# Regrouping and renaming the never-awaited marker semaphores of the many-head attention phase

A Trainium2 kernel in raw Bass, reviewed for correctness before it was run.

## The reference

~~~python
import numpy as np
import jax
import jax.numpy as jnp
def _softmax(x, axis=-1):
    return jax.nn.softmax(x, axis=axis)
def _gelu(x):
    return jax.nn.gelu(x, approximate=True)
def _silu(x):
    return jax.nn.silu(x)
def _sigmoid(x):
    return jax.nn.sigmoid(x)
def _layernorm(x, axis=-1, eps=1e-05):
    m = jnp.mean(x, axis=axis, keepdims=True)
    v = jnp.var(x, axis=axis, keepdims=True)
    return (x - m) / jnp.sqrt(v + eps)
def _scatter_add(tgt, idx, src, axis=0):
    return tgt.at[idx].add(src)
def _segment_sum(src, seg, n):
    return jax.ops.segment_sum(src, seg, n)
kernel_name = 'mk_xattn_ffn_d2_seqx_r8_aed0cd'
def setup_inputs(seed: int=0):
    np.random.seed(seed)
    _w = jnp.asarray
    def _rec_inputs():
        import jax
        import jax.numpy as jnp
        _rk = jax.random.key(seed)
        x = 0.0002417 + 0.9998 * jax.random.normal(jax.random.fold_in(_rk, 1), (1, 1024, 128), jnp.float32)
        _lenS = 1024 - jax.random.randint(jax.random.fold_in(_rk, 7), (1,), 0, max(1, 1024 // 4) + 1, jnp.int32)
        _lenS2 = 6404 - jax.random.randint(jax.random.fold_in(_rk, 8), (1,), 0, max(1, 6404 // 4) + 1, jnp.int32)
        _ctx_1024P = jax.random.normal(jax.random.fold_in(_rk, 11), (1, 16, 128), jnp.float32)
        _ctx_1024c = jax.random.dirichlet(jax.random.fold_in(_rk, 511), 0.3 * jnp.ones((16,), jnp.float32), (1, 6404))
        _ctx_1024t = jnp.einsum('bsk,bkd->bsd', _ctx_1024c, _ctx_1024P)
        _ctx_1024t = _ctx_1024t * jax.lax.rsqrt(jnp.mean(jnp.square(_ctx_1024t)) + 1e-12) * 0.953939
        ctx_1024 = 7.22013e-05 + 1.00017 * (_ctx_1024t + 0.3 * jax.random.normal(jax.random.fold_in(_rk, 611), (1, 6404, 128), jnp.float32))
        return (x, ctx_1024)
    x, ctx_1024 = _rec_inputs()
    def _L0_xattn_setup():
        import jax, jax.numpy as jnp
        import numpy as np
        D_MODEL = 128
        B, S = (4, 256)
        key = jax.random.key(seed)
        ks = jax.random.split(key, 10)
        s = 1.0 / np.sqrt(D_MODEL)
        return {'k': jax.random.normal(ks[0], (B, S, D_MODEL), jnp.float32), 'v': jax.random.normal(ks[1], (B, S, D_MODEL), jnp.float32), 'q': jax.random.normal(ks[2], (B, S, D_MODEL), jnp.float32), 'Wk': jax.random.normal(ks[3], (D_MODEL, D_MODEL), jnp.float32) * s, 'Wv': jax.random.normal(ks[4], (D_MODEL, D_MODEL), jnp.float32) * s, 'bv': jnp.zeros((D_MODEL,), jnp.float32), 'Wq': jax.random.normal(ks[5], (D_MODEL, D_MODEL), jnp.float32) * s, 'bq': jnp.zeros((D_MODEL,), jnp.float32), 'Wo': jax.random.normal(ks[6], (D_MODEL, D_MODEL), jnp.float32) * s, 'bo': jnp.zeros((D_MODEL,), jnp.float32)}
    _L0_xattn_all = _L0_xattn_setup()
    _L0_xattn_in = {k: v for k, v in _L0_xattn_all.items() if k in ('Wk', 'Wv', 'bv', 'Wq', 'bq', 'Wo', 'bo')}
    del _L0_xattn_all
    def _L0_ffn_setup():
        import jax, jax.numpy as jnp
        import numpy as np
        N_EXP = 8
        TOP_K = 2
        CAP_FACTOR = 1.25
        NEG_INF = -1000000000.0
        def _moe_forward(x, w_g, c_fc, c_proj):
            B, T, D = x.shape
            N = B * T
            xf = x.reshape(N, D)
            logits = xf @ w_g
            topv, topi = jax.lax.top_k(logits, TOP_K)
            full = jnp.full_like(logits, NEG_INF)
            full = full.at[jnp.arange(N)[:, None], topi].set(topv)
            probs = jax.nn.softmax(full, axis=-1)
            capacity = int(TOP_K * CAP_FACTOR * N / N_EXP)
            capacity += capacity % 2
            mask = jax.nn.one_hot(jnp.swapaxes(topi, 0, 1), N_EXP, dtype=jnp.int32)
            rank = jnp.cumsum(mask.reshape(TOP_K * N, N_EXP), axis=0).reshape(TOP_K, N, N_EXP) - 1
            mask = mask * (rank < capacity)
            rank_sel = jnp.sum(mask * rank, axis=-1)
            wts = jnp.sum(mask * probs[None], axis=-1)
            cb = jnp.zeros((N, N_EXP, capacity), x.dtype)
            tok = jnp.arange(N)
            for k in range(TOP_K):
                cb = cb.at[tok, topi[:, k], rank_sel[k]].add(wts[k])
            sec_mask = (cb != 0).astype(x.dtype)
            exp_batches = jnp.einsum('nec,nd->ecd', sec_mask, xf)
            h = jax.nn.gelu(jnp.einsum('ecd,edh->ech', exp_batches, c_fc), approximate=False)
            exp_out = jnp.einsum('ech,ehd->ecd', h, c_proj)
            out = jnp.einsum('nec,ecd->nd', cb, exp_out)
            return out.reshape(B, T, D)
        key = jax.random.key(seed)
        k1, k2, k3, k4 = jax.random.split(key, 4)
        B, T, D = (4, 64, 128)
        H = 4 * D
        x = jax.random.normal(k1, (B, T, D), jnp.float32)
        w_g = jax.random.normal(k2, (D, N_EXP), jnp.float32) * 0.02
        c_fc = jax.random.normal(k3, (N_EXP, D, H), jnp.float32) * 0.02
        c_proj = jax.random.normal(k4, (N_EXP, H, D), jnp.float32) * 0.02
        return {'x': x, 'w_g': w_g, 'c_fc': c_fc, 'c_proj': c_proj}
    _L0_ffn_all = _L0_ffn_setup()
    _L0_ffn_in = {k: v for k, v in _L0_ffn_all.items() if k in ('w_g', 'c_fc', 'c_proj')}
    del _L0_ffn_all
    def _L1_xattn_setup():
        import jax, jax.numpy as jnp
        import numpy as np
        DIM = 128
        NUM_HEADS = 16
        DIM_HEAD = 64
        INNER = NUM_HEADS * DIM_HEAD
        SCALE = DIM_HEAD ** (-0.5)
        def _layernorm(x, gamma, beta, eps=1e-05):
            mu = jnp.mean(x, axis=-1, keepdims=True)
            var = jnp.mean(jnp.square(x - mu), axis=-1, keepdims=True)
            return (x - mu) * jax.lax.rsqrt(var + eps) * gamma + beta
        key = jax.random.key(seed)
        ks = jax.random.split(key, 8)
        B, SQ, SK = (2, 256, 512)
        x = jax.random.normal(ks[0], (B, SQ, DIM), dtype=jnp.float32)
        context = jax.random.normal(ks[1], (B, SK, DIM), dtype=jnp.float32)
        ln_gamma = jnp.ones((DIM,), jnp.float32)
        ln_beta = jnp.zeros((DIM,), jnp.float32)
        w_q = jax.random.normal(ks[2], (DIM, INNER), dtype=jnp.float32) / np.sqrt(DIM)
        w_kv = jax.random.normal(ks[3], (DIM, 2 * INNER), dtype=jnp.float32) / np.sqrt(DIM)
        w_out = jax.random.normal(ks[4], (INNER, DIM), dtype=jnp.float32) / np.sqrt(INNER)
        b_out = jnp.zeros((DIM,), jnp.float32)
        gate = jnp.array([0.5], jnp.float32)
        return {'x': x, 'context': context, 'ln_gamma': ln_gamma, 'ln_beta': ln_beta, 'w_q': w_q, 'w_kv': w_kv, 'w_out': w_out, 'b_out': b_out, 'gate': gate}
    _L1_xattn_all = _L1_xattn_setup()
    _L1_xattn_in = {k: v for k, v in _L1_xattn_all.items() if k in ('ln_gamma', 'ln_beta', 'w_q', 'w_kv', 'w_out', 'b_out', 'gate')}
    del _L1_xattn_all
    def _L1_ffn_setup():
        import jax, jax.numpy as jnp
        import numpy as np
        EMB = 128
        FF = 4 * EMB
        def _ternary(w):
            scale = jnp.maximum(jnp.mean(jnp.abs(w)), 1e-08)
            w_t = jnp.clip(jnp.round(w / scale), -1.0, 1.0)
            return w + jax.lax.stop_gradient(w_t - w)
        key = jax.random.key(seed)
        kx, k1, k2, kb1, kb2 = jax.random.split(key, 5)
        x = jax.random.normal(kx, (4, 256, EMB), dtype=jnp.float32)
        lim1 = 1.0 / np.sqrt(EMB)
        lim2 = 1.0 / np.sqrt(FF)
        W1 = jax.random.uniform(k1, (FF, EMB), jnp.float32, -lim1, lim1)
        b1 = jax.random.uniform(kb1, (FF,), jnp.float32, -lim1, lim1)
        W2 = jax.random.uniform(k2, (EMB, FF), jnp.float32, -lim2, lim2)
        b2 = jax.random.uniform(kb2, (EMB,), jnp.float32, -lim2, lim2)
        return {'x': x, 'W1': W1, 'b1': b1, 'W2': W2, 'b2': b2}
    _L1_ffn_all = _L1_ffn_setup()
    _L1_ffn_in = {k: v for k, v in _L1_ffn_all.items() if k in ('W1', 'b1', 'W2', 'b2')}
    del _L1_ffn_all
    return {'x': x, 'ctx_1024': ctx_1024, 'L0_xattn_Wk': _L0_xattn_in['Wk'], 'L0_xattn_Wv': _L0_xattn_in['Wv'], 'L0_xattn_bv': _L0_xattn_in['bv'], 'L0_xattn_Wq': _L0_xattn_in['Wq'], 'L0_xattn_bq': _L0_xattn_in['bq'], 'L0_xattn_Wo': _L0_xattn_in['Wo'], 'L0_xattn_bo': _L0_xattn_in['bo'], 'L0_ffn_w_g': _L0_ffn_in['w_g'], 'L0_ffn_c_fc': _L0_ffn_in['c_fc'], 'L0_ffn_c_proj': _L0_ffn_in['c_proj'], 'L1_xattn_ln_gamma': _L1_xattn_in['ln_gamma'], 'L1_xattn_ln_beta': _L1_xattn_in['ln_beta'], 'L1_xattn_w_q': _L1_xattn_in['w_q'], 'L1_xattn_w_kv': _L1_xattn_in['w_kv'], 'L1_xattn_w_out': _L1_xattn_in['w_out'], 'L1_xattn_b_out': _L1_xattn_in['b_out'], 'L1_xattn_gate': _L1_xattn_in['gate'], 'L1_ffn_W1': _L1_ffn_in['W1'], 'L1_ffn_b1': _L1_ffn_in['b1'], 'L1_ffn_W2': _L1_ffn_in['W2'], 'L1_ffn_b2': _L1_ffn_in['b2']}
def reference(x, ctx_1024, L0_xattn_Wk, L0_xattn_Wv, L0_xattn_bv, L0_xattn_Wq, L0_xattn_bq, L0_xattn_Wo, L0_xattn_bo, L0_ffn_w_g, L0_ffn_c_fc, L0_ffn_c_proj, L1_xattn_ln_gamma, L1_xattn_ln_beta, L1_xattn_w_q, L1_xattn_w_kv, L1_xattn_w_out, L1_xattn_b_out, L1_xattn_gate, L1_ffn_W1, L1_ffn_b1, L1_ffn_W2, L1_ffn_b2):
    import jax
    import jax.numpy as jnp
    def _L0_xattn_ref(k, v, q, Wk, Wv, bv, Wq, bq, Wo, bo):
        import jax, jax.numpy as jnp
        import numpy as np
        D_MODEL = 128
        B, S = (4, 256)
        kp = jnp.einsum('bsd,ed->bse', k, Wk)
        vp = jnp.einsum('bsd,ed->bse', v, Wv) + bv
        qp = jnp.einsum('bsd,ed->bse', q, Wq) + bq
        scale = 1.0 / jnp.sqrt(jnp.float32(kp.shape[-1]))
        scores = jnp.einsum('bqd,bkd->bqk', qp, kp) * scale
        probs = jax.nn.softmax(scores, axis=-1)
        ctx = jnp.einsum('bqk,bkd->bqd', probs, vp)
        return jnp.einsum('bqd,ed->bqe', ctx, Wo) + bo
    def _L0_ffn_ref(x, w_g, c_fc, c_proj):
        import jax, jax.numpy as jnp
        import numpy as np
        N_EXP = 8
        TOP_K = 2
        CAP_FACTOR = 1.25
        NEG_INF = -1000000000.0
        def _moe_forward(x, w_g, c_fc, c_proj):
            B, T, D = x.shape
            N = B * T
            xf = x.reshape(N, D)
            logits = xf @ w_g
            topv, topi = jax.lax.top_k(logits, TOP_K)
            full = jnp.full_like(logits, NEG_INF)
            full = full.at[jnp.arange(N)[:, None], topi].set(topv)
            probs = jax.nn.softmax(full, axis=-1)
            capacity = int(TOP_K * CAP_FACTOR * N / N_EXP)
            capacity += capacity % 2
            mask = jax.nn.one_hot(jnp.swapaxes(topi, 0, 1), N_EXP, dtype=jnp.int32)
            rank = jnp.cumsum(mask.reshape(TOP_K * N, N_EXP), axis=0).reshape(TOP_K, N, N_EXP) - 1
            mask = mask * (rank < capacity)
            rank_sel = jnp.sum(mask * rank, axis=-1)
            wts = jnp.sum(mask * probs[None], axis=-1)
            cb = jnp.zeros((N, N_EXP, capacity), x.dtype)
            tok = jnp.arange(N)
            for k in range(TOP_K):
                cb = cb.at[tok, topi[:, k], rank_sel[k]].add(wts[k])
            sec_mask = (cb != 0).astype(x.dtype)
            exp_batches = jnp.einsum('nec,nd->ecd', sec_mask, xf)
            h = jax.nn.gelu(jnp.einsum('ecd,edh->ech', exp_batches, c_fc), approximate=False)
            exp_out = jnp.einsum('ech,ehd->ecd', h, c_proj)
            out = jnp.einsum('nec,ecd->nd', cb, exp_out)
            return out.reshape(B, T, D)
        return _moe_forward(x, w_g, c_fc, c_proj)
    def _L1_xattn_ref(x, context, ln_gamma, ln_beta, w_q, w_kv, w_out, b_out, gate):
        import jax, jax.numpy as jnp
        import numpy as np
        DIM = 128
        NUM_HEADS = 16
        DIM_HEAD = 64
        INNER = NUM_HEADS * DIM_HEAD
        SCALE = DIM_HEAD ** (-0.5)
        def _layernorm(x, gamma, beta, eps=1e-05):
            mu = jnp.mean(x, axis=-1, keepdims=True)
            var = jnp.mean(jnp.square(x - mu), axis=-1, keepdims=True)
            return (x - mu) * jax.lax.rsqrt(var + eps) * gamma + beta
        B, SQ, _ = x.shape
        SK = context.shape[1]
        xn = _layernorm(x, ln_gamma, ln_beta)
        q = (xn @ w_q).reshape(B, SQ, NUM_HEADS, DIM_HEAD)
        kv = context @ w_kv
        k, v = jnp.split(kv, 2, axis=-1)
        k = k.reshape(B, SK, NUM_HEADS, DIM_HEAD)
        v = v.reshape(B, SK, NUM_HEADS, DIM_HEAD)
        scores = jnp.einsum('bqhd,bkhd->bhqk', q * SCALE, k)
        attn = jax.nn.softmax(scores, axis=-1)
        out = jnp.einsum('bhqk,bkhd->bqhd', attn, v).reshape(B, SQ, INNER)
        out = out @ w_out + b_out
        return out * jnp.tanh(gate[0])
    def _L1_ffn_ref(x, W1, b1, W2, b2):
        import jax, jax.numpy as jnp
        import numpy as np
        EMB = 128
        FF = 4 * EMB
        def _ternary(w):
            scale = jnp.maximum(jnp.mean(jnp.abs(w)), 1e-08)
            w_t = jnp.clip(jnp.round(w / scale), -1.0, 1.0)
            return w + jax.lax.stop_gradient(w_t - w)
        h = jnp.einsum('bsd,fd->bsf', x, _ternary(W1)) + b1
        h = jax.nn.gelu(h, approximate=False)
        out = jnp.einsum('bsf,df->bsd', h, _ternary(W2)) + b2
        return out
    x = x + _L0_xattn_ref(ctx_1024, ctx_1024, _layernorm(x, axis=-1), L0_xattn_Wk, L0_xattn_Wv, L0_xattn_bv, L0_xattn_Wq, L0_xattn_bq, L0_xattn_Wo, L0_xattn_bo)
    x = x + _L0_ffn_ref(_layernorm(x, axis=-1), L0_ffn_w_g, L0_ffn_c_fc, L0_ffn_c_proj)
    x = x + _L1_xattn_ref(_layernorm(x, axis=-1), ctx_1024, L1_xattn_ln_gamma, L1_xattn_ln_beta, L1_xattn_w_q, L1_xattn_w_kv, L1_xattn_w_out, L1_xattn_b_out, L1_xattn_gate)
    x = x + _L1_ffn_ref(_layernorm(x, axis=-1), L1_ffn_W1, L1_ffn_b1, L1_ffn_W2, L1_ffn_b2)
    return x
_drawn_inputs = setup_inputs
def setup_inputs(seed=0):
    import zlib
    import numpy as np
    out = dict(_drawn_inputs(seed))
    spreads = {'L0_xattn_bv': (0.0, 0.1),
     'L0_xattn_bq': (0.0, 0.337),
     'L0_xattn_bo': (0.0, 0.1),
     'L1_xattn_ln_gamma': (1.0, 0.6),
     'L1_xattn_ln_beta': (0.0, 0.8),
     'L1_xattn_b_out': (0.0, 0.1)}
    factors = {'L1_ffn_b1': 8.0, 'L1_ffn_b2': 200.0}
    for name, (base, spread) in spreads.items():
        noise = np.random.default_rng([zlib.crc32(name.encode()), seed]).standard_normal(out[name].shape)
        drawn = base * np.exp(spread * noise) if base else spread * noise
        out[name] = jnp.asarray(drawn.astype(out[name].dtype))
    for name, factor in factors.items():
        out[name] = (out[name] * factor).astype(out[name].dtype)
    return out
~~~

## The kernel before

This version passed the check below.

Parts that the change does not touch are left out, as marked.

~~~python
from contextlib import ExitStack
import concourse.bass as bass
from concourse import mybir
F32 = mybir.dt.float32
F32R = mybir.dt.float32r
ALU = mybir.AluOpType
ACT = mybir.ActivationFunctionType
AX_X = mybir.AxisListType.X
P = 128
NQ = 1024
QT = NQ // P
BANK = 512
HALVES = NQ // BANK
NK = 6404
TILES = NK // P
TAIL = NK - TILES * P
CHUNKS = NK // BANK
CHUNK_TAIL = NK - CHUNKS * BANK
PAIR = 2 * P
BODIES = TILES // 4
EPS = 1e-5
HEADS = 16
DH = 64
FF = 512
FFC = FF // P
NE = 8
CAPACITY = 320
RING = 4
assert TILES == 4 * BODIES + 2 and P * QT == NQ
class Core:
# ... lines 31 to 33 left out
    def sb(self, name, shape, dt=F32, ctx=None):
        return (ctx or self.stay).enter_context(self.nc.sbuf_tensor(name, shape, dt))
    def psum(self, name, shape, ctx, dt=F32):
        return ctx.enter_context(self.nc.psum_tensor(name, shape, dt))
    def sem(self, name):
        return self.stay.enter_context(self.nc.semaphore(name))
# ... lines 40 to 73 left out
def max_blocks(pe, dve, banks, qp, ctx_r, maxbuf, full, empty, blocks):
# ... lines 75 to 95 left out
    if dve is not None:
        dve.sem_inc(empty, 2)
        with dve.Fori(0, CHUNKS) as c:
            dve_chunk(c, BANK)
        dve_chunk(CHUNKS, CHUNK_TAIL)
def prepare(core, g):
    nc = core.nc
    with ExitStack() as ctx:
# ... lines 104 to 128 left out
        @block.sync
        def _(sp):
            sp.dma_start(g.x[:, :, :], g.in_x).then_inc(x_in, 16)
            for dst, src in ((wqT, g.d_wqT), (wk, g.d_wk), (bq, g.d_bq)):
                sp.dma_start(dst[:, :], src).then_inc(small_in, 16)
            sp.dma_start(g.ctxT[:, 0:half], g.d_ctxT[:, 0:half]).then_inc(ctx_in[0], 16)
            sp.dma_start(g.ctxT[:, half:NK], g.d_ctxT[:, half:NK]).then_inc(ctx_in[1], 16)
            for dst, src in g.later_loads:
                sp.dma_start(dst, src).then_inc(g.later_in, 16)
        @block.gpsimd
        def _(pool):
# ... lines 140 to 149 left out
        def _(dve):
# ... lines 151 to 154 left out
            layernorm(dve, step, g.x[:, :, :], xn[:, :, :], stat, square[:, :, :], var_ready, root_ready)
            dve.sem_inc(ready, 1)
            dve.wait_ge(small_in, 48)
            dve.tensor_copy(wk_r[:, :], wk[:, :]).then_inc(wk_ready, 1)
# ... lines 159 to 208 left out
def attention_one_head(core, g):
    nc = core.nc
    scale = float(P) ** -0.5
    with ExitStack() as ctx:
# ... lines 213 to 221 left out
        aux = core.psum("aux0", [P, 2, BANK], ctx)
        staged, kv_psum = core.sem("staged0"), core.sem("kv_psum0")
        k_hi_ready, k_lo_ready, v_ready = core.sem("k_hi_ready0"), core.sem("k_lo_ready0"), core.sem("v_ready0")
        s_ready, p_ready, pv_done, den_done = (core.sem(n + "0") for n in ("s_ready", "p_ready", "pv_done", "den_done"))
# ... lines 226 to 230 left out
        def _(pool):
            def copy(w, slot, keys=PAIR):
                pool.tensor_copy(stage[:, slot, 0:keys], g.ctxT[:, bass.ds(w * PAIR, keys)]).then_inc(staged, 1)
            copy(0, 0)
            copy(1, 1)
# ... lines 236 to 244 left out
        def _(pe):
            def kv(w, slot, keys=PAIR):
                pe.wait_ge(staged, w + 1)
                pe.matmul(aux[:, slot, 0:keys], g.wkT[:, :], stage[:, slot, 0:keys], start=True, stop=True)
                for i in range(2 if keys > P else 1):
# ... lines 250 to 333 left out
        def _(dve):
# ... lines 335 to 339 left out
            def gather(n, i, keys=P):
                dve.wait_ge(p_ready, n + 3)
                dve.wait_ge(den_done, n + RING)
                dve.tensor_tensor(den[0:keys, :], den[0:keys, :], p_ring[0:keys, i, :], ALU.add).then_inc(den_done, 1)
            dve.sem_inc(p_ready, 2)
            dve.sem_inc(pv_done, RING)
            dve.memset(den[:, :], 0.0).then_inc(den_done, RING)
            dve.wait_ge(g.later_in, 16 * len(g.later_loads))
# ... lines 348 to 368 left out
def experts(core, g):
    nc, d = core.nc, g.d
    with ExitStack() as ctx:
# ... lines 372 to 400 left out
        @block.sync
        def _(sp):
            def load(e, i):
                sp.dma_start(up[:, i, :], d["c_fc"][bass.ds(e, 1)].rearrange("o p f -> p (o f)")).then_inc(up_in[i], 16)
                sp.dma_start(down[:, i, :, :], down_rows[bass.ds(e, 1)].rearrange("o p c d -> p (o c) d"))\
                    .then_inc(down_in[i], 16)
            sp.dma_start(w_g[:, :], d["w_g"]).then_inc(wg_in, 16)
            load(0, 0)
            load(1, 1)
            with sp.Fori(0, NE // 2 - 1) as b:
                for i in range(2):
                    sp.wait_ge(y_psum, 2 * (2 * b + i) + 4)
                    load(2 * b + 2 + i, i)
        @block.gpsimd
# ... lines 415 to 477 left out
        def _(act):
            act.sem_inc(hidden_ready, 2)
            square_root(act, stat, var_ready, root_ready)
            def activate(step, half):
# ... lines 482 to 494 left out
        def _(dve):
            dve.sem_inc(mixed, 2)
            dve.sem_inc(y_psum, 2)
            step = chain(dve, chained)
            layernorm(dve, step, g.x[:, :, :], xn[:, :, :], stat, square[:, :, :], var_ready, root_ready)
            dve.sem_inc(xn_ready, 1)
            dve.wait_ge(turned, 1)
            dve.tensor_copy(xnT[:, :].rearrange("p (b n) -> p b n", b=2), h_banks[:, 0:2, :]).then_inc(xnT_ready, 1)
# ... lines 503 to 515 left out
            step(dve.tensor_tensor(best[:, :], top[:, 1, :], top[:, 0, :], ALU.subtract))
            dve.sem_inc(gap_ready, 1)
            step(dve.memset(earlier[:, 0, :], 0.0))
            for b in range(1, 2 * QT):
                step(dve.tensor_tensor(earlier[:, b, :], earlier[:, b - 1, :], chosen[:, b - 1, :], ALU.add))
            dve.sem_inc(chosen_ready, 1)
            dve.wait_ge(exp_ready, 1)
            step(dve.tensor_scalar(prob[:, 1, :], prob[:, 0, :], 1.0, None, ALU.add))
# ... lines 524 to 541 left out
def feed_forward(core, g):
    nc = core.nc
    with ExitStack() as ctx:
# ... lines 545 to 555 left out
        @block.sync
        def _(sp):
            out = g.out.rearrange("o (h t p) d -> h p (o t) d", p=P, h=2)
            for half in range(2):
                sp.wait_ge(done, half + 1)
                sp.dma_start(out[half], g.x[:, 4 * half:4 * half + 4, :]).then_inc(stored, 16)
            sp.wait_ge(stored, 32)
        @block.tensor
        def _(pe):
# ... lines 565 to 588 left out
        @block.vector
        def _(dve):
            step = chain(dve, chained)
            layernorm(dve, step, g.x[:, :, :], xn[:, :, :], stat, square[:, :, :], var_ready, root_ready)
            dve.sem_inc(xn_ready, 1)
            dve.wait_ge(turned, 1)
            dve.tensor_copy(xnT[:, :].rearrange("p (b n) -> p b n", b=2), h_banks[:, 0:2, :]).then_inc(xnT_ready, 1)
            step(dve.tensor_tensor(g.x[:, :, :], g.x[:, :, :], b2[:, :].unsqueeze(1).to_broadcast([P, QT, P]), ALU.add))
            for half in range(2):
                dve.wait_ge(y_psum, half + 1)
                x = g.x[:, 4 * half:4 * half + 4, :]
                dve.tensor_tensor(x, x, y_banks[:, half, :, :], ALU.add).then_inc(done, 1)
def many_heads(core, g):
    nc, d = core.nc, g.d
    pairs = HEADS // 2
    units = 2 * (TILES + 1)
    pool_units = units // 4
    vector_units = units - pool_units
    kvs = TILES // 2 + 1
    blocks = 2 * QT
    in_body = 2 * (1 + blocks // 2)
    tail_kv = BODIES * in_body
    tail_max = tail_kv + 1
    next_kv = tail_max + blocks
    sums_at = next_kv + 1
    negs = sums_at + 1
    spread_at = negs + 4
    per_pair = spread_at + 2
    before = 4 + 1
    scale = float(DH) ** -0.5
    with ExitStack() as ctx:
        def sb(name, shape, dt=F32):
            return core.sb(name, shape, dt, ctx)
        w_q, w_kv = sb("w_q", [P, HEADS * DH]), sb("w_kv", [P, 2 * HEADS * DH])
        w_kT = sb("w_kT", [P, HEADS, P])
        gamma, beta = sb("gamma", [P, P]), sb("beta", [P, P])
        stat, xnT = sb("stat2", [P, 4 * QT]), sb("xnT2", [P, NQ])
        wq_twice = sb("wq_twice", [P, 2, P])
        wkT_r = sb("wkT_r", [P, 2, P], F32R)
        wk_hi, wk_lo = sb("wk_hi", [P, 2, P], F32R), sb("wk_lo", [P, 2, P], F32R)
        wv_pair = sb("wv_pair", [P, 2, P])
        q1 = [[sb(f"q1_{a}{j}", [P, NQ], F32R) for j in range(2)] for a in range(2)]
        q2 = [[sb(f"q2_{a}{j}", [P, NQ], F32R) for j in range(2)] for a in range(2)]
        k1 = [sb(f"k1_{j}", [P, 4 * P], F32R) for j in range(2)]
        k2 = [sb(f"k2_{j}", [P, 4 * P], F32R) for j in range(2)]
        k_raw = sb("k_raw", [P, PAIR])
        qp = sb("qp", [P, 2 * NQ], F32R)
        v = sb("v", [P, 4, P])
        stage, stage_lo = sb("stage", [P, 2, PAIR]), sb("stage_lo", [P, 2, PAIR], F32R)
        p_ring = sb("p_ring", [P, RING, NQ])
        den = [sb(f"den_{j}", [P, NQ]) for j in range(2)]
        den_pool = sb("den_pool", [P, NQ])
        maxbuf, negmax = sb("maxbuf", [P, blocks, CHUNKS + 1]), sb("negmax", [P, blocks])
        neg_pad = sb("neg_pad", [P, blocks, DH])
        o_raw = sb("o_raw", [P, 2, BANK])
        inverse = sb("inverse", [P, BANK])
        select = sb("select", [P, 2, P])
        xn, square = (p_ring[:, i, :].rearrange("p (t d) -> p t d", t=QT) for i in range(2))
        banks = core.psum("banks_d", [P, 8, BANK], ctx)
        s_banks = banks[:, 0:4, :].rearrange("p (h b) n -> p h (b n)", h=2)
        o_banks, aux = banks[:, 4:6, :], banks[:, 6:8, :]
        def named(*names):
            return [core.sem(n) for n in names]
        w_in, consts, chained, var_ready, root_ready, xn_ready, turned, xnT_ready = named(
            "w_in_d", "consts_d", "chained_d", "var_ready_d", "root_ready_d", "xn_ready_d", "turned_d", "xnT_ready_d")
        prep_staged, kvw_staged, staged, stage_free, pair_begun = named(
            "prep_staged", "kvw_staged", "staged", "stage_free", "pair_begun")
        max_full, max_empty, max_done = named("max_full_d", "max_empty_d", "max_done")
        aux_full = core.sem("aux_full")
        aux_free = named("aux_free0", "aux_free1")
        max_found, neg_ready = named("max_found", "neg_ready")
        q_full, q_hi_ready, q_low_ready, q2_ready, qp_full, qp_copied = named(
            "q_full_d", "q_hi_ready_d", "q_low_ready_d", "q2_ready", "qp_full", "qp_copied")
        k_copied, k_rounded, k_split = named("k_copied", "k_rounded", "k_split")
        s_ready, p_ready, pv_done, den_done, inverted = named(
            "s_ready", "p_ready", "pv_done", "den_done", "inverted")
        pool_done, pool_clear, wk_rounded = named("pool_done", "pool_clear", "wk_rounded")
        o_copied, o_seen = named("o_copied", "o_seen")
        o_out = g.o_out
        def free(half, j):
            return half + j // 2 + 1
        def used(half, j):
            return half + j // 2 + 2
        def full(half, j):
            return 2 * half + j + 1
        def kv_entry(pair, b, u_in_body, last=False):
            if last:
                return pair.half + b, pair.j + u_in_body
            return pair.half + (in_body // 2) * b, pair.j + (in_body // 2) * u_in_body
        def by_pool(l):
            return l % 4 == 2
        def vector_sums(pair, b, l):
            return vector_units * pair.index + 6 * b + RING + l - (l + 2) // 4 + 1
        def pool_sums(pair, b, l):
            return pool_units * pair.index + 2 * b + 1 + (l + 2) // 4
        class Pair:
            def __init__(self, pp, parity, has_next=True, has_second=True):
                self.parity, self.has_next, self.has_second = parity, has_next, has_second
                self.index = 2 * pp + parity
                self.half, self.j = per_pair * pp, before + per_pair * parity
                self.sums = self.j + (sums_at if has_next else 2 * BODIES + 1)
                self.spread = self.j + spread_at if has_next else self.sums + 1
                self.unit, self.kv = units * self.index, kvs * self.index
        def all_pairs(eng, run):
            with eng.Fori(0, pairs // 2 - 1) as pp:
                run(Pair(pp, 0))
                run(Pair(pp, 1))
            run(Pair(pairs // 2 - 1, 0, has_second=False))
            run(Pair(pairs // 2 - 1, 1, has_next=False, has_second=False))
        block = ctx.enter_context(nc.Block())
        @block.sync
        def _(sp):
            for dst, src in ((gamma[:, :], d["gamma"].partition_broadcast(P)),
                             (beta[:, :], d["beta"].partition_broadcast(P)), (w_q[:, :], d["w_q"]),
                             (w_kT[0:DH], d["w_kT"].rearrange("(h e) d -> e h d", e=DH)),
                             (w_kT[DH:P], d["w_kT"].rearrange("(h e) d -> e h d", e=DH)), (w_kv[:, :], d["w_kv"])):
                sp.dma_start(dst, src).then_inc(w_in, 16)
            for dst, src in g.last_loads:
                sp.dma_start(dst, src).then_inc(g.last_in, 16)
            sp.sem_inc(o_out, 64)
            def store(pair):
                at = bass.ds(pair.index, 1)
                for j in range(2):
                    sp.wait_ge(aux_free[(pair.spread + j) % 2], used(pair.half, pair.spread + j))
                    sp.sem_inc(o_seen, 1)
                for half in range(2):
                    for j in range(2):
                        sp.dma_start(g.o_dram[at, j, :, half * BANK:(half + 1) * BANK].rearrange("o e q -> (o e) q"),
                                     o_raw[half * DH:(half + 1) * DH, j, :]).then_inc(o_out, 16)
            all_pairs(sp, store)
        @block.gpsimd
        def _(pool):
            def prep_weights(index):
                for j in range(2):
                    for i in range(2):
                        pool.tensor_copy(wq_twice[:, j, i * DH:(i + 1) * DH], w_q[:, bass.ds((2 * index + j) * DH, DH)])
                last = pool.tensor_copy(wkT_r[:, :, :], w_kT[:, bass.ds(2 * index, 2), :])
                last.then_inc(prep_staged, 1)
            def kv_weights(index, parity):
                pool.tensor_copy(wk_hi[:, parity, :], w_kv[:, bass.ds(index * P, P)]).then_inc(wk_rounded, 1)
                pool.wait_ge(wk_rounded, index + 1)
                pool.sem_inc(stage_free, 1)
                pool.tensor_tensor(wk_lo[:, parity, :], w_kv[:, bass.ds(index * P, P)],
                                   wk_hi[:, parity, :].bitcast(F32), ALU.subtract)
                pool.tensor_copy(wv_pair[:, parity, :], w_kv[:, bass.ds(index * P + HEADS * DH, P)])\
                    .then_inc(kvw_staged, 1)
            def copy(u, slot, keys=PAIR):
                pool.tensor_tensor(stage_lo[:, slot, 0:keys], g.ctxT[:, bass.ds(u * PAIR, keys)],
                                   g.ctx_r[:, bass.ds(u * PAIR, keys)].bitcast(F32), ALU.subtract)
                pool.tensor_copy(stage[:, slot, 0:keys], g.ctxT[:, bass.ds(u * PAIR, keys)]).then_inc(staged, 1)
            cleared = chain(pool, consts)
            cleared(pool.memset(neg_pad[:, :, :], 0.0))
            cleared(pool.memset(select[:, :, :], 0.0))
            for i in range(4):
                cleared(pool.memset(select[32 * i:32 * i + 1, i // 2, (i % 2) * DH:(i % 2 + 1) * DH], 1.0))
            for j in range(2):
                cleared(pool.memset(k2[j][DH:P, :].bitcast(F32), 0.0))
                cleared(pool.memset(k2[j][DH:DH + 1, :].bitcast(F32), 1.0))
            for tile in (*den, den_pool):
                cleared(pool.memset(tile[:, :], 0.0))
            pool.sem_inc(pool_clear, 3)
            pool.sem_inc(pool_done, 1)
            pool.wait_ge(w_in, 96)
            prep_weights(0)
            kv_weights(0, 0)
            copy(0, 0)
            copy(1, 1)
            pool.wait_ge(qp_full, 2)
            prep_weights(1)
            def slot_free(entries):
                pool.wait_ge(aux_full, entries)
                pool.sem_inc(stage_free, 1)
            def feed(pair):
                start = 2 * pair.half + pair.j
                def at_body(b, i):
                    return full(*kv_entry(pair, b, i, not pair.has_next))
                def gather(b, l):
                    pool.wait_ge(p_ready, pair.unit + 8 * b + l + 3)
                    pool.wait_ge(pool_done, pool_sums(pair, b, l) - 1)
                    pool.tensor_tensor(den_pool[:, :], den_pool[:, :], p_ring[:, (2 * pair.parity + l) % RING, :],
                                       ALU.add).then_inc(pool_done, 1)
                slot_free(start)
                copy(2, 0)
                slot_free(at_body(0, 0))
                copy(3, 1)
                gather(0, 2)
                if pair.has_second:
                    pool.wait_ge(qp_full, 2 * pair.index + 4)
                    pool.sem_inc(stage_free, 1)
                    prep_weights(pair.index + 2)
                if pair.has_next:
                    kv_weights(pair.index + 1, 1 - pair.parity)
                gather(0, 6)
                with pool.Fori(1, BODIES - 1) as b:
                    slot_free(at_body(b - 1, 1))
                    copy(2 * b + 2, 0)
                    slot_free(at_body(b, 0))
                    copy(2 * b + 3, 1)
                    gather(b, 2)
                    gather(b, 6)
                slot_free(at_body(BODIES - 2, 1))
                copy(2 * BODIES, 0)
                slot_free(at_body(BODIES - 1, 0))
                copy(2 * BODIES + 1, 1, TAIL)
                gather(BODIES - 1, 2)
                gather(BODIES - 1, 6)
                gather(BODIES, 2)
                if pair.has_next:
                    slot_free(at_body(BODIES - 1, 1))
                    copy(0, 0)
                    slot_free(full(pair.half, pair.j + tail_kv))
                    copy(1, 1)
                    pool.wait_ge(aux_full, full(pair.half, pair.sums))
                    pool.sem_inc(stage_free, 1)
                    for tile in (*den, den_pool):
                        pool.memset(tile[:, :], 0.0).then_inc(pool_clear, 1)
                    pool.wait_ge(pool_clear, 3 * pair.index + 6)
                    pool.sem_inc(stage_free, 1)
            all_pairs(pool, feed)
        @block.tensor
        def _(pe):
            def entry(half, j):
                pe.wait_ge(aux_free[j % 2], free(half, j))
                return aux[:, j % 2, :]
            def kv(half, j, w, u, parity, slot, keys=PAIR):
                bank = entry(half, j)
                pe.wait_ge(staged, w + 1)
                m = min(P, keys)
                ctx_hi, ctx_lo = g.ctx_r[:, bass.ds(u * PAIR, keys)], stage_lo[:, slot, 0:keys]
                for i, (w_part, c_part) in enumerate(((wk_hi, ctx_hi), (wk_hi, ctx_lo), (wk_lo, ctx_hi))):
                    pe.matmul(bank[:, 0:keys], w_part[:, parity, :], c_part, start=(i == 0), stop=(i == 2))
                for i in range(2 if keys > P else 1):
                    last = pe.matmul(bank[0:m, PAIR + i * P:PAIR + (i + 1) * P], stage[:, slot, i * P:i * P + m],
                                     wv_pair[:, parity, :], start=True, stop=True)
                last.then_inc(aux_full, 1)
            def max_block(half, j, blk, at, width=BANK):
                pe.matmul(entry(half, j)[:, 0:width], qp[:, blk * P:(blk + 1) * P], g.ctx_r[:, bass.ds(at, width)],
                          start=True, stop=True).then_inc(aux_full, 1)
            q_banks = (s_banks[:, 1, :].rearrange("p (h n) -> p h n", h=HALVES), o_banks)
            def make_q(index, head):
                pe.wait_ge(prep_staged, index + 1)
                for h in range(HALVES):
                    last = pe.matmul(q_banks[head][:, h, :], wq_twice[:, head, :], xnT[:, h * BANK:(h + 1) * BANK],
                                     start=True, stop=True)
                last.then_inc(q_full, 1)
            def make_qp(index, parity, head):
                pe.wait_ge(q_low_ready, 2 * index + head + 1)
                for h in range(HALVES):
                    last = pe.matmul(q_banks[head][:, h, :], wkT_r[:, head, :],
                                     q1[parity][head][:, h * BANK:(h + 1) * BANK], start=True, stop=True)
                last.then_inc(qp_full, 1)
            def negated(half, j, index, first=0, end=4):
                pe.wait_ge(neg_ready, index + 1)
                for i in range(first, end):
                    bank = entry(half, j + i)
                    for t in range(4):
                        last = pe.matmul(bank[DH:P, t * P:(t + 1) * P], neg_pad[:, 4 * i + t, :], g.ident[:, :],
                                         start=True, stop=True)
                    last.then_inc(aux_full, 1)
            def scores_part(parity, l, j, k_part, q_part):
                head, slot = l % 2, (l // 2) % 4
                for h in range(HALVES):
                    last = pe.matmul(s_banks[:, head, h * BANK:(h + 1) * BANK], k_part[head][:, slot * P:(slot + 1) * P],
                                     q_part[parity][head][:, h * BANK:(h + 1) * BANK], start=(j == 0), stop=(j == 1))
                return last
            def scores_first(n, parity, l, w=None):
                pe.wait_ge(p_ready, n + 1)
                if w is not None:
                    pe.wait_ge(k_split, w + 2)
                scores_part(parity, l, 0, k1, q1)
            def scores_second(parity, l):
                scores_part(parity, l, 1, k2, q2).then_inc(s_ready, 1)
            def scores(n, parity, l, w=None):
                scores_first(n, parity, l, w)
                scores_second(parity, l)
            def weighted(n, parity, l, keys=P):
                pe.wait_ge(p_ready, n + 3)
                head, slot, ring = l % 2, (l // 2) % 4, (2 * parity + l) % RING
                for h in range(HALVES):
                    last = pe.matmul(o_banks[h * DH:(h + 1) * DH, head, :], v[0:keys, slot, head * DH:(head + 1) * DH],
                                     p_ring[0:keys, ring, h * BANK:(h + 1) * BANK], start=False, stop=False,
                                     skip_group_check=True)
                last.then_inc(pv_done, 1)
# ... lines 872 to 887 left out
            for head in range(2):
                make_q(1, head)
            pe.wait_ge(kvw_staged, 1)
            kv(0, 4, 0, 0, 0, 0)
            for head in range(2):
# ... lines 893 to 897 left out
            def run(pair):
# ... lines 899 to 913 left out
                for l in range(6):
# ... lines 915 to 925 left out
                    if l == 5 and pair.has_next:
                        pe.wait_ge(kvw_staged, pair.index + 2)
                        kv(half, j0 + next_kv, w0 + kvs, 0, 1 - parity, 0)
                    if l > 0:
# ... lines 930 to 948 left out
                if pair.has_next:
                    negated(half, j0 + negs, pair.index + 1, 0, 1)
                    pe.wait_ge(o_copied, 2 * pair.index + 2)
                    if pair.has_second:
                        make_q(pair.index + 2, 1)
# ... lines 954 to 972 left out
        def _(act):
# ... lines 974 to 1023 left out
            def run(pair):
# ... lines 1025 to 1042 left out
                for head in range(2):
                    act.activation(o_raw[:, head, :], o_banks[:, head, :], ACT.Copy).then_inc(o_copied, 1)
                if pair.has_next:
                    shift_rows(half, j0 + negs, 1 - parity, 0, 1)
# ... lines 1047 to 1056 left out
        def _(dve):
# ... lines 1058 to 1062 left out
            def second_q(parity, head):
                dve.tensor_copy(q2[parity][head][0:DH, :], q1[parity][head][0:DH, :].bitcast(F32))\
                    .then_inc(q2_ready, 1)
            def reduce(half, j, blk, chunk, width=BANK):
                dve.wait_ge(aux_full, full(half, j))
                dve.tensor_reduce(maxbuf[:, blk, bass.ds(chunk, 1)], aux[:, j % 2, 0:width], AX_X, ALU.max)\
                    .then_inc(aux_free[j % 2], 1)
            def low_part(head, w, slot, keys=PAIR):
                at, rows = slot * PAIR, slice(head * DH, (head + 1) * DH)
                dve.wait_ge(k_rounded, w + 1)
                last = dve.tensor_tensor(k2[head][0:DH, at:at + keys], k_raw[rows, 0:keys],
                                         k1[head][rows, at:at + keys].bitcast(F32), ALU.subtract)
                if head == 1:
                    last.then_inc(k_split, 1)
            def low_parts(w, slot, keys=PAIR):
                low_part(0, w, slot, keys)
                low_part(1, w, slot, keys)
            def gather(pair, b, l, keys=P):
                if by_pool(l):
                    return
                n, parity = pair.unit + 8 * b + l, pair.parity
                dve.wait_ge(p_ready, n + 3)
                dve.wait_ge(den_done, vector_sums(pair, b, l) - (1 if l % 4 == 3 else 2))
                acc = den[l % 2][0:keys, :]
                dve.tensor_tensor(acc, acc, p_ring[0:keys, (2 * parity + l) % RING, :], ALU.add).then_inc(den_done, 1)
            def maxima(index, half=None, j=None):
                if j is not None:
                    for i in range(2):
                        dve.wait_ge(aux_free[(j - i) % 2], used(half, j - i))
                dve.tensor_reduce(negmax[:, :], maxbuf[:, :, :], AX_X, ALU.max).then_inc(max_found, 1)
                dve.wait_ge(max_found, index + 1)
                dve.tensor_scalar(neg_pad[:, :, 0], negmax[:, :], -1.0, None, ALU.mult).then_inc(neg_ready, 1)
            dve.sem_inc(aux_free[0], 1)
            dve.sem_inc(aux_free[1], 1)
            dve.sem_inc(p_ready, 2)
            dve.sem_inc(k_split, 1)
            dve.sem_inc(pv_done, RING)
            dve.sem_inc(den_done, RING)
            step = chain(dve, chained)
            layernorm(dve, step, g.x[:, :, :], xn, stat, square, var_ready, root_ready, 1)
            layernorm(dve, step, xn, xn, stat, square, var_ready, root_ready, 2)
            dve.wait_ge(w_in, 96)
            step(dve.tensor_tensor(xn, xn, gamma[:, :].unsqueeze(1).to_broadcast([P, QT, P]), ALU.mult))
            step(dve.tensor_tensor(xn, xn, beta[:, :].unsqueeze(1).to_broadcast([P, QT, P]), ALU.add))
            dve.sem_inc(xn_ready, 1)
            dve.wait_ge(turned, 1)
            dve.tensor_copy(xnT[:, :], s_banks[:, 0, :]).then_inc(xnT_ready, 1)
            for head in range(2):
                low_q(0, 0, head)
            for head in range(2):
                second_q(0, head)
            max_blocks(None, dve, banks, qp, g.ctx_r, maxbuf, max_full, max_empty, blocks)
            dve.wait_ge(max_empty, 2 + (CHUNKS + 1) * blocks // 4)
            dve.sem_inc(max_done, 1)
            dve.wait_ge(consts, 1)
            maxima(0)
            for head in range(2):
                low_q(1, 1, head)
            for head in range(2):
                second_q(1, head)
            dve.wait_ge(consts, 10)
            low_parts(0, 0)
            def run(pair):
                parity, half, j0, n0 = pair.parity, pair.half, pair.j, pair.unit
                dve.wait_ge(pool_clear, 3 * pair.index + 3)
                dve.sem_inc(pair_begun, 1)
                with dve.Fori(0, BODIES) as b:
                    for l in range(8):
                        for i in range(2):
                            if 2 * (l % 4) + i in (3, 4):
                                low_part(l % 4 - 1, pair.kv + 2 * b + l // 4 + 1, (l // 4 + 1) % 2)
                            if i == 0:
                                gather(pair, b, l)
                            if pair.has_next:
                                e = l // 4 * (in_body // 2) + 1 + 2 * (l % 4) + i
                                reduce(half + (in_body // 2) * b, j0 + e, 2 * l + i, b)
                for l in range(6):
                    if l == 2:
                        low_parts(pair.kv + kvs - 1, 1, TAIL)
                    gather(pair, BODIES, l, P if l < 4 else TAIL)
                    if l < 4 and pair.has_next:
                        for i in range(4):
                            reduce(half, j0 + tail_max + 4 * l + i, 4 * l + i, CHUNKS, CHUNK_TAIL)
                    if l == 3 and pair.has_next:
                        maxima(pair.index + 1, half, j0 + tail_max + blocks - 1)
                if pair.has_next:
                    low_parts(pair.kv + kvs, 0)
                dve.wait_ge(aux_full, full(half, pair.sums))
                dve.tensor_copy(inverse[:, :], aux[:, pair.sums % 2, :]).then_inc(aux_free[pair.sums % 2], 1)
                for part in range(2):
                    if pair.has_second:
                        low_q(pair.index + 2, parity, part)
                    dve.wait_ge(aux_free[pair.sums % 2], used(half, pair.sums))
                    cols = inverse[:, part * PAIR:(part + 1) * PAIR]
                    dve.reciprocal(cols, cols).then_inc(inverted, 1)
                if pair.has_second:
                    for head in range(2):
                        second_q(parity, head)
                dve.wait_ge(o_copied, 2 * pair.index + 2)
                for head in range(2):
                    dve.wait_ge(aux_full, full(half, pair.spread + head))
                    dve.tensor_tensor(o_raw[:, head, :], o_raw[:, head, :], aux[:, (pair.spread + head) % 2, :],
                                      ALU.mult).then_inc(aux_free[(pair.spread + head) % 2], 1)
            all_pairs(dve, run)
def join_heads(core, g):
    nc = core.nc
    pairs = HEADS // 2
    with ExitStack() as ctx:
        w_out, b_out, gate, w, tern = g.w_out, g.b_out, g.gate, g.w, g.tern
        o_all = core.sb("o_all", [P, pairs, NQ], ctx=ctx)
        less = core.sb("less", [P, 2, FF], ctx=ctx)
        size = core.sb("size", [P, 2], ctx=ctx)
        bound = core.sb("bound", [P, 2, 2], ctx=ctx)
        y_banks = core.psum("y_banks2", [P, QT, P], ctx)
        s_bank = core.psum("s_bank3", [P, BANK], ctx)
        names = ("gate_ready", "y_psum2", "chained_j", "size_ready", "size_psum")
        gate_ready, y_psum, chained, size_ready, size_psum = (core.sem(n) for n in names)
        o_in = [core.sem(f"o_in{p}") for p in range(pairs)]
        block = ctx.enter_context(nc.Block())
        @block.sync
        def _(sp):
            for p in range(pairs):
                if p == pairs - 1:
                    sp.wait_ge(g.o_out, 64 * pairs + 64)
                elif p == 0:
                    sp.wait_ge(g.o_out, 64 * pairs)
                sp.dma_start(o_all[:, p, :], g.o_dram[p].rearrange("j e q -> (j e) q")).then_inc(o_in[p], 16)
        @block.scalar
        def _(act):
            act.wait_ge(g.last_in, 16 * len(g.last_loads))
            for i in range(2):
# ... lines 1194 to 1229 left out
_NAMES = ("x", "ctxT", "wq0T", "wk0T", "wk0", "wv0T", "wo0T", "bq0", "bv0", "bo0", "w_g", "c_fc", "c_proj", "w_q", "w_kv",
# ... lines 1231 to 1233 left out
def build(nc, d, out):
    with ExitStack() as stay:
# ... lines 1236 to 1242 left out
        g.o_dram = nc.dram_tensor("o_scratch", (HEADS // 2, 2, DH, NQ), F32).ap()
# ... lines 1244 to 1277 left out
def kernel(**inputs):
# ... lines 1279 to 1295 left out
    for name in _NAMES:
        arrays[f"in_{name}"] = np.ascontiguousarray(a[name])
        d[name] = nc.dram_tensor(f"in_{name}", a[name].shape, mybir.dt.from_np(a[name].dtype), kind="ExternalInput").ap()
    out = nc.dram_tensor("out_x", (1, NQ, P), F32, kind="ExternalOutput").ap()
# ... lines 1300 to 1303 left out
~~~

## The change

In the sixteen-head attention phase, three engines follow some of their waits with a `sem_inc` on a semaphore that only marks that the wait was met. The edit gives these markers one naming scheme, `pool_waited`, `vector_waited` and `sync_waited`, replacing `stage_free`, `pair_begun` and `o_seen`, and declares them together. The data flow, the waits and the order of instructions on each engine are meant to stay the same.

~~~diff
--- before.py
+++ after.py
@@ -650,10 +650,10 @@
         def named(*names):
             return [core.sem(n) for n in names]
         w_in, consts, chained, var_ready, root_ready, xn_ready, turned, xnT_ready = named(
             "w_in_d", "consts_d", "chained_d", "var_ready_d", "root_ready_d", "xn_ready_d", "turned_d", "xnT_ready_d")
-        prep_staged, kvw_staged, staged, stage_free, pair_begun = named(
-            "prep_staged", "kvw_staged", "staged", "stage_free", "pair_begun")
+        prep_staged, kvw_staged, staged = named("prep_staged", "kvw_staged", "staged")
+        pool_waited, vector_waited, sync_waited = named("pool_waited", "vector_waited", "sync_waited")
         max_full, max_empty, max_done = named("max_full_d", "max_empty_d", "max_done")
         aux_full = core.sem("aux_full")
         aux_free = named("aux_free0", "aux_free1")
         max_found, neg_ready = named("max_found", "neg_ready")
@@ -662,9 +662,9 @@
         k_copied, k_rounded, k_split = named("k_copied", "k_rounded", "k_split")
         s_ready, p_ready, pv_done, den_done, inverted = named(
             "s_ready", "p_ready", "pv_done", "den_done", "inverted")
         pool_done, pool_clear, wk_rounded = named("pool_done", "pool_clear", "wk_rounded")
-        o_copied, o_seen = named("o_copied", "o_seen")
+        o_copied, = named("o_copied")
         o_out = g.o_out
         def free(half, j):
             return half + j // 2 + 1
         def used(half, j):
@@ -709,9 +709,9 @@
             def store(pair):
                 at = bass.ds(pair.index, 1)
                 for j in range(2):
                     sp.wait_ge(aux_free[(pair.spread + j) % 2], used(pair.half, pair.spread + j))
-                    sp.sem_inc(o_seen, 1)
+                    sp.sem_inc(sync_waited, 1)
                 for half in range(2):
                     for j in range(2):
                         sp.dma_start(g.o_dram[at, j, :, half * BANK:(half + 1) * BANK].rearrange("o e q -> (o e) q"),
                                      o_raw[half * DH:(half + 1) * DH, j, :]).then_inc(o_out, 16)
@@ -726,9 +726,9 @@
                 last.then_inc(prep_staged, 1)
             def kv_weights(index, parity):
                 pool.tensor_copy(wk_hi[:, parity, :], w_kv[:, bass.ds(index * P, P)]).then_inc(wk_rounded, 1)
                 pool.wait_ge(wk_rounded, index + 1)
-                pool.sem_inc(stage_free, 1)
+                pool.sem_inc(pool_waited, 1)
                 pool.tensor_tensor(wk_lo[:, parity, :], w_kv[:, bass.ds(index * P, P)],
                                    wk_hi[:, parity, :].bitcast(F32), ALU.subtract)
                 pool.tensor_copy(wv_pair[:, parity, :], w_kv[:, bass.ds(index * P + HEADS * DH, P)])\
                     .then_inc(kvw_staged, 1)
@@ -756,9 +756,9 @@
             pool.wait_ge(qp_full, 2)
             prep_weights(1)
             def slot_free(entries):
                 pool.wait_ge(aux_full, entries)
-                pool.sem_inc(stage_free, 1)
+                pool.sem_inc(pool_waited, 1)
             def feed(pair):
                 start = 2 * pair.half + pair.j
                 def at_body(b, i):
                     return full(*kv_entry(pair, b, i, not pair.has_next))
@@ -773,9 +773,9 @@
                 copy(3, 1)
                 gather(0, 2)
                 if pair.has_second:
                     pool.wait_ge(qp_full, 2 * pair.index + 4)
-                    pool.sem_inc(stage_free, 1)
+                    pool.sem_inc(pool_waited, 1)
                     prep_weights(pair.index + 2)
                 if pair.has_next:
                     kv_weights(pair.index + 1, 1 - pair.parity)
                 gather(0, 6)
@@ -798,13 +798,13 @@
                     copy(0, 0)
                     slot_free(full(pair.half, pair.j + tail_kv))
                     copy(1, 1)
                     pool.wait_ge(aux_full, full(pair.half, pair.sums))
-                    pool.sem_inc(stage_free, 1)
+                    pool.sem_inc(pool_waited, 1)
                     for tile in (*den, den_pool):
                         pool.memset(tile[:, :], 0.0).then_inc(pool_clear, 1)
                     pool.wait_ge(pool_clear, 3 * pair.index + 6)
-                    pool.sem_inc(stage_free, 1)
+                    pool.sem_inc(pool_waited, 1)
             all_pairs(pool, feed)
         @block.tensor
         def _(pe):
             def entry(half, j):
@@ -1124,9 +1124,9 @@
             low_parts(0, 0)
             def run(pair):
                 parity, half, j0, n0 = pair.parity, pair.half, pair.j, pair.unit
                 dve.wait_ge(pool_clear, 3 * pair.index + 3)
-                dve.sem_inc(pair_begun, 1)
+                dve.sem_inc(vector_waited, 1)
                 with dve.Fori(0, BODIES) as b:
                     for l in range(8):
                         for i in range(2):
                             if 2 * (l % 4) + i in (3, 4):
~~~

## The check

The check is the build for the chip, then a run in the instruction-level simulator with its race detector on. The run must end, and the outputs must be finite and agree with the reference within bounds. The ways it can end:

A. it passes
B. a data race: two accesses to the same memory (SBUF, PSUM or DRAM) that nothing orders, a PSUM bank conflict among them
C. a semaphore race: a wait that different increments can meet, or an increment or clear that is not ordered with a wait and can change what the wait sees
D. deadlock or hang: instructions wait on each other for ever, whether the build finds the cycle, the simulator stops, or the run times out
E. NaN or inf turns up in an output or on the way
F. wrong values: finite, but they differ from the reference by more than the check allows
G. a read of memory that was never written or still holds another tile's data, or an access out of bounds
H. the build refuses the kernel: no space, an operand or instruction that the hardware rules do not allow, or a check of the builder such as low-precision accumulation
I. the chip stops the program with an error

## The review, before the run

The diff moves no matmul, copy, DMA or wait. The review therefore asks whether the renaming is complete, whether an increment changed engine, count or place, and whether the new declarations are legal.

**Completeness of the rename (least trusted).** `stage_free` was incremented in five places, all on GpSimd: `kv_weights`, `slot_free`, the `has_second` branch, and twice in the closing `has_next` branch of `feed`. All five now read `pool.sem_inc(pool_waited, 1)`. `pair_begun` had one visible use, in the Vector engine's `run`, which is now `vector_waited`. `o_seen` had one, in `store`, which is now `sync_waited`.

The omitted TensorE and ScalarE lines could still hold an old name, which would stop the build with a Python name error. Nothing suggests that they do:
- TensorE orders its reads of `stage` by `pe.wait_ge(staged, w + 1)`.
- GpSimd's reuse of a stage slot is ordered by `aux_full`.
- ScalarE's write of `o_raw` needs the stores finished, which `o_out` counts.
- DVE's pair start is gated by `pool_clear`.

None of these needs a wait on a marker.

**Waits against increments.** No visible `wait_ge` names a marker before or after the change, so no threshold can go wrong. With NK = 6404, TILES is 50, TAIL is 4 and BODIES is 12.
- `pool_waited`: pairs 0 to 5 each give 2 + 1 + 1 + 20 + 2 + 4 = 30. Pair 6 gives 29 and pair 7 gives 24. The first `kv_weights(0, 0)` adds 1, for a total of 234, the same as `stage_free` had.
- `vector_waited`: 8, one per pair.
- `sync_waited`: 16, two per pair.

**Semaphore race.** Each marker is incremented by one engine only. It is never cleared in the code shown and has no waiter, so different increments cannot meet one wait.

**Order carried by the marker instruction.** Each `sem_inc` still directly follows the same wait. Examples are `pool.wait_ge(wk_rounded, index + 1)` before the read of `wk_hi`, and `dve.wait_ge(pool_clear, 3 * pair.index + 3)` before the body loop. In `store`, the two waits on `aux_free` are still separated by a `sem_inc` inside the `j` loop. If the marker exists to carry a wait before the next one, it still does.

**Declarations.** `named` returns a list, so `o_copied, = named("o_copied")` unpacks one element correctly; without the comma `o_copied` would be a list. The first call unpacks three names from three strings, and the second does the same in matching order. Seven semaphores replace seven, so the total is unchanged. Later semaphores may receive other numbers, but the visible code addresses them only through handles.

**Name clashes.** Names live as long as `stay`, so a duplicate across phases could matter. Most visible names of the other phases carry suffixes such as `0`, `2` and `_j`, and no visible name equals any of the three new ones. The omitted parts leave a small doubt.

**Buffers and PSUM banks.**
- `stage` and `stage_lo` are rewritten only after `slot_free`, whose threshold is unchanged.
- `den` and `den_pool` are cleared after `full(pair.half, pair.sums)`, as before.
- `o_raw` is stored after both `used(pair.half, pair.spread + j)` waits, as before.
- `aux` alternates banks under `aux_full` and `aux_free`, which are untouched.
- `wk_hi`, `wk_lo` and `wv_pair` keep their parity slots and `kvw_staged`.

**Shapes, dtypes, initialisation and numerics.** No operand, tile, start flag or constant changes. The preceding version's passing result therefore carries over to all of them.

Chances: A 96%, B 0.5%, C 0.7%, D 0.5%, E 0.1%, F 0.2%, G 0.2%, H 1.7%, I 0.1%.

Forecast: A.

## The result

The version passed the check.

## Why

The diff touches no data path. Each changed line either declares semaphores or increments a marker that no printed line waits on. The version before passed the same check, so a new failure had to come from the names, the counts or the order of the marker instructions.

**Names.** A leftover old name would stop the build with a Python name error. `stage_free` had five uses, all on GpSimd: in `kv_weights`, in `slot_free`, in the `has_second` branch, and twice in the closing `has_next` branch of `feed`. All five now read `pool.sem_inc(pool_waited, 1)`. `pair_begun` and `o_seen` had one printed use each, and both are replaced. The TensorE and ScalarE lines left out could have held an old name. The build traces every engine's code and it passed, so none is left on a line it ran.

**Declarations.** `named` returns a list, and `o_copied, = named("o_copied")` takes out its one element. Without the comma, `o_copied` would be a list, and `dve.wait_ge(o_copied, 2 * pair.index + 2)` would be handed a list instead of a semaphore. The other two calls unpack three names from three strings in the same order. Exchanging `staged` and `kvw_staged` in one of the two lists would only relabel both handles. Seven semaphores replace seven.

**Counts.** BODIES is 12, so `pool.Fori(1, BODIES - 1)` makes ten trips with two markers each.
- Pairs 0 to 5 each give 2 + 1 + 1 + 20 + 2 + 4 = 30.
- Pair 6 lacks the `has_second` marker and gives 29.
- Pair 7 has neither branch and gives 24.
- The first `kv_weights(0, 0)` adds one, for 234 in all, the same as `stage_free` reached.

`vector_waited` reaches 8 and `sync_waited` 16, again as before. No threshold depends on any of these.

**Order.** Each marker still stands directly after the same wait on the same engine.
- The read of `wk_hi` into `wk_lo` still follows `pool.wait_ge(wk_rounded, index + 1)`.
- A stage slot is refilled only after `pool.wait_ge(aux_full, entries)`.
- The clearing of `den` and `den_pool` at the end of a pair follows `pool.wait_ge(aux_full, full(pair.half, pair.sums))`.
- The Vector engine enters a pair after `dve.wait_ge(pool_clear, 3 * pair.index + 3)`.
- The stores of `o_raw` follow both waits on `aux_free[(pair.spread + j) % 2]`.

One slip that would have mattered is replacing an old name with a semaphore that is waited on. If `slot_free` had incremented `staged`, TensorE's `pe.wait_ge(staged, w + 1)` could pass before the copy it stands for, and two sources of increments could meet that wait. The new names have one incrementing engine each and no printed waiter.

**Not settled.** Whether the markers are needed at all is open. They sit between a wait and what follows it (another wait, an engine instruction, a DMA or a loop) and may serve to carry that wait. No run is shown of a version without them, or with one marker shared by several engines.

## On a chip

No run on a chip is shown. Nothing in the diff adds or drops an access, so the question is the same as for the version before: the Trainium skill's page "PSUM — Partial Sum Buffer" says that two engines on one bank and quadrant at once raise an error, and that separation still rests in the code on `aux_full`, `aux_free` and the other unchanged waits.

## The review in hindsight

The review was right. Two steps decided it: listing every printed use of the three old names, and noting that no printed `wait_ge` names a marker, so that no threshold could go wrong. It also checked the one piece of syntax that could bite, the trailing comma in `o_copied, = named("o_copied")`, and that each marker kept its place after its wait.

It named the omitted TensorE and ScalarE lines as the place of least trust and gave a reason, from the waits in view, why they should not need a marker. Its remark that `o_out` guards ScalarE's write of `o_raw` was an inference, since ScalarE's wait is not printed. It was one of four reasons given why no omitted line should wait on a marker; the passing build bears out that conclusion, not the remark itself.

## What to carry to other kernels

When a change renames or regroups semaphores, list every increment and every wait on each old name, and check that each new one has the same engine, count and place. For a semaphore with no waiter, the total cannot break a threshold; what remains to check includes a leftover name, a name clash, a bad unpacking, and an increment moved onto a semaphore that someone waits on. Keep the instruction after the wait where it was until it is known what ordering it carries; one passing run without it would not settle that.
